# A change to a kernel

A Trainium2 kernel in Tile for eight cores. Each change is traced through the code before it is run; then its result is given, and at the end why.

## The inputs

From the reference program:

~~~python
kernel_name = 'mk_adj_seq_d2_adj_r2_edc3fb'
~~~

The reference program's inputs, by name, type and shape, before any split over the cores:

~~~text
x: bfloat16 [64, 128, 256]
adj: bfloat16 [64, 128, 128]
L0_gnn_Wq: bfloat16 [256, 256]
L0_gnn_bq: bfloat16 [256]
L0_gnn_Wk: bfloat16 [256, 256]
L0_gnn_bk: bfloat16 [256]
L0_gnn_Wv: bfloat16 [256, 256]
L0_gnn_bv: bfloat16 [256]
L0_gnn_Wo: bfloat16 [256, 256]
L0_gnn_bo: bfloat16 [256]
L0_gnn_g1: bfloat16 [256]
L0_gnn_b1: bfloat16 [256]
L0_gnn_g2: bfloat16 [256]
L0_gnn_b2: bfloat16 [256]
L0_gnn_Wf1: bfloat16 [256, 1024]
L0_gnn_bf1: bfloat16 [1024]
L0_gnn_Wf2: bfloat16 [1024, 256]
L0_gnn_bf2: bfloat16 [256]
L1_gnn_W1: bfloat16 [256, 256]
L1_gnn_a_src1: bfloat16 [8, 32]
L1_gnn_a_dst1: bfloat16 [8, 32]
L1_gnn_g1: bfloat16 [256]
L1_gnn_b1: bfloat16 [256]
L1_gnn_W2: bfloat16 [256, 256]
L1_gnn_a_src2: bfloat16 [1, 256]
L1_gnn_a_dst2: bfloat16 [1, 256]
L1_gnn_g2: bfloat16 [256]
L1_gnn_b2: bfloat16 [256]
~~~

## The kernel

This version passes the check below. Parts that the changes do not touch are left out, as marked.

~~~python
import math
import concourse.bass as bass
import concourse.tile as tile
from concourse import mybir
from concourse.libnrt import PhysicalAddress
from concourse.masks import make_identity
from concourse.replica_groups import get_dma_mask_from_physical, logical_to_physical_core_id
from concourse.kernels.custom_comms.operand import get_peer_info
BF = mybir.dt.bfloat16
F32 = mybir.dt.float32
AF = mybir.ActivationFunctionType
OP = mybir.AluOpType
# ... lines 13 to 15 left out
G = 8
NP = 4
D = 256
H = 8
# ... lines 20 to 25 left out
def kernel(tc, ins, outs):
# ... lines 27 to 29 left out
    with ExitStack() as ctx:
        ctx.enter_context(nc.allow_low_precision(reason="bf16 activations"))
        ctx.enter_context(nc.allow_non_contiguous_dma(reason="small"))
        cst = ctx.enter_context(tc.tile_pool(name="cst", bufs=1))
        wk = ctx.enter_context(tc.tile_pool(name="wk", bufs=2))
        w4 = ctx.enter_context(tc.tile_pool(name="w4", bufs=4))
        sm = ctx.enter_context(tc.tile_pool(name="sm", bufs=8))
        ps = ctx.enter_context(tc.tile_pool(name="ps", bufs=8, space=bass.MemoryType.PSUM))
        dr = ctx.enter_context(tc.tile_pool(name="dr", bufs=4, space=bass.MemoryType.DRAM))
        def mm():
            return ps.tile([128, 512], F32, name="mm")
        def mmb():
            return ps.tile([128, 1024], BF, name="mm")
        cur = {"load": None, "insts": []}
        NS = mybir.DependencyInfo(mybir.DependencyClass.NoSync, mybir.DependencyReason.DATA)
        def phase(table, after=()):
            ld = nc.scalar.preload_act_table_set(table)
            for i in cur["insts"] + list(after):
                tc.add_manual_dep(ld.ins, i.ins.name, NS, reason="table phase")
            cur["load"], cur["insts"] = ld, []
        def act(**kw):
            i = nc.scalar.activation(**kw)
            if kw["func"] in (AF.Exp, AF.Ln, AF.Gelu):
                tc.add_manual_dep(i.ins, cur["load"].ins.name, NS, reason="table phase")
                cur["insts"].append(i)
            return i
        EXPS, GELU = "natural_log_exp_and_others", "gelu_and_others"
        phase(EXPS)
        res = cst.tile([128, 2, NP * 512], BF, name="res")
        xs = cst.tile([128, G, D], BF, name="xs")
# ... lines 60 to 87 left out
        wk_ = wload("L0_gnn_Wk", D)
        nc.sync.dma_start(out=xs[:, 4:8], in_=xr[:, 4:8])
        wv = wload("L0_gnn_Wv", D)
        nc.sync.dma_start(out=adjs[:], in_=adj.rearrange("g p m -> p g m"))
        wo = wload("L0_gnn_Wo", D)
        rows = cst.tile([1, 6, 256], BF, name="rows")
        nc.sync.dma_start(out=rows[:, 0, :], in_=ins["L0_gnn_bo"][:].unsqueeze(0))
        nc.sync.dma_start(out=rows[:, 1, :], in_=ins["L0_gnn_bf2"][:].unsqueeze(0))
        vload(vecs[1])
        wf1 = wload("L0_gnn_Wf1", 1024)
        wf2 = wload("L0_gnn_Wf2", D, kt=8)
        w1x = cst.tile([128, 2, 264], BF, name="w1x")
        nc.sync.dma_start(out=w1x[:, :, 0:256], in_=ins["L1_gnn_W1"].rearrange("(k p) n -> p k n", p=128))
        w2x = cst.tile([128, 2, 257], BF, name="w2x")
        nc.sync.dma_start(out=w2x[:, :, 0:256], in_=ins["L1_gnn_W2"].rearrange("(k p) n -> p k n", p=128))
        nc.sync.dma_start(out=rows[:, 2, :], in_=ins["L1_gnn_a_src1"].rearrange("h k -> (h k)").unsqueeze(0))
        nc.sync.dma_start(out=rows[:, 3, :], in_=ins["L1_gnn_a_dst1"].rearrange("h k -> (h k)").unsqueeze(0))
        nc.sync.dma_start(out=rows[:, 4, :], in_=ins["L1_gnn_a_src2"][:])
        nc.sync.dma_start(out=rows[:, 5, :], in_=ins["L1_gnn_a_dst2"][:])
        ident = cst.tile([128, 128], BF, name="ident")
        make_identity(nc, ident[:])
        ones = cst.tile([128, 128], BF, name="ones")
        nc.gpsimd.memset(ones[:], 1.0)
# ... lines 111 to 116 left out
        cm1 = cst.tile([128, 1], F32, name="cm1")
        nc.gpsimd.memset(cm1[:], C1)
        pc = cst.tile([128, 64], F32, name="pc")
        def col(n, c):
            return pc[:, row[n] + c:row[n] + c + 1]
        def ln_stats(src, n, eps, act=act):
            st = sm.tile([128, n, 6], F32, name="lnst")
            mv = sm.tile([128, n, 2], F32, name="lnmv")
            for i, a in enumerate(src):
                nc.vector.bn_stats(out=st[:, i, :], in_=a)
            for i in range(n):
                nc.vector.bn_aggr(out=mv[:, i, :], in_=st[:, i, :])
            rs = sm.tile([128, n], F32, name="lnrs")
            act(out=rs[:], in_=mv[:, :, 1], func=AF.Ln, bias=eps[:], scale=1.0)
            act(out=rs[:], in_=rs[:], func=AF.Exp, scale=-0.5)
            nm = sm.tile([128, n], F32, name="lnnm")
            nc.vector.scalar_tensor_tensor(out=nm[:], in0=mv[:, :, 0], scalar=-1.0, in1=rs[:], op0=OP.mult, op1=OP.mult)
            return rs, nm
# ... lines 135 to 152 stand in the diff
            pt = mmb()
            v = pt[:].rearrange("p (c t) -> p c t", c=2)
            for c in range(2):
                for i in range(n):
                    nc.tensor.transpose(v[:, c, i * 128:(i + 1) * 128], xn[:, i, c * 128:(c + 1) * 128], ident[:])
            for c in range(2):
                affine(engs[c], dst[:, c, :], v[:, c, 0:n * 128], col(gname, c), col(bname, c))
        def affine(e, dst, src, sc, bi):
            if e == "a":
                act(out=dst, in_=src, func=AF.Identity, bias=bi, scale=sc if sc is not None else 1.0)
            elif sc is None:
                nc.vector.tensor_scalar(out=dst, in0=src, scalar1=bi, scalar2=None, op0=OP.add)
            else:
                nc.vector.tensor_scalar(out=dst, in0=src, scalar1=sc, scalar2=bi, op0=OP.mult, op1=OP.add)
        def pcols(i):
            ptp = mmb()
            nc.tensor.transpose(ptp[:, 0:32], prms[i][:], ident[0:32, 0:32])
            nc.vector.tensor_copy(out=pc[:, 32 * i:32 * i + 32], in_=ptp[:, 0:32])
        pcols(0)
        qT = cst.tile([128, 2, 1024], BF, name="qT")
        kT = cst.tile([128, 2, 1024], BF, name="kT")
        V = cst.tile([128, G, H, 33], BF, name="V")
        nc.gpsimd.memset(V[:, :, :, 32:33], 1.0)
        m0 = cst.tile([128, G, 128], BF, name="m0")
        m1 = cst.tile([128, G, 128], BF, name="m1")
        bor = cst.tile([128, 256], BF, name="bor")
        bfr = cst.tile([128, 256], BF, name="bfr")
        def l0_proj(q):
# ... lines 181 to 234 stand in the diff
        hb = hid
        attn = cst.tile([128, G, D], BF, name="attn")
        attT = cst.tile([128, 2, 1024], BF, name="attT")
        Es = {}
        def l0_sc(p):
# ... lines 240 to 245 stand in the diff
                        for r_ in range(2):
                            rg = 2 * half + r_
                            rp = slice(32 * rg, 32 * rg + 32)
                            t = slice((g0 + j) * 128, (g0 + j + 1) * 128)
# ... lines 250 to 317 stand in the diff
        blk = cst.tile([48, 8, 128], BF, name="blk")
        sel = cst.tile([48, 8, 128], BF, name="sel")
        for o in (0, 32):
            nc.gpsimd.tensor_copy(out=blk[o:o + 16], in_=ident[o:o + 16, o:o + 8].unsqueeze(2).to_broadcast([16, 8, 128]))
            nc.gpsimd.tensor_copy(out=sel[o:o + 16], in_=ident[o:o + 16, o + 8:o + 16].unsqueeze(2).to_broadcast([16, 8, 128]))
# ... lines 323 to 351 stand in the diff
        snd = [cst.tile([128, 512], BF, name=f"snd{p}") for p in range(NP)]
        rts = {}
        def l1_a1(p):
# ... lines 355 to 388 stand in the diff
                for h in range(4):
# ... lines 390 to 466 stand in the diff
            nc.gpsimd.tensor_copy(out=wc[:, :, 17:18], in_=ws2[:, :, 0:1])
            sq = cst.tile([128, 2, 2, 18], BF, name="gsq")
            for k in range(2):
                for (lo, hi, gn, bn) in ((0, 16, "L1_gnn_g1", "L1_gnn_b1"), (16, 18, "L1_gnn_g2", "L1_gnn_b2")):
# ... lines 471 to 483 stand in the diff
            for (lo, hi, lim) in ((0, 8, 24.0), (8, 16, 70.0), (16, 17, 24.0), (17, 18, 70.0)):
# ... lines 485 to 510 stand in the diff
                    with tc.For_i(0, G, 1) as g:
                        slow(sl, g)
        joined = cst.tile([128, 1], BF, name="joined")
        nc.gpsimd.memset(res[:, 1, 0:1], 0.0)
        def slow(sl, g):
            A = nc.scalar.activation
            t = bass.ds(g * 128, 128)
            def norm(src, eps, gn, bn):
                rs, nm = ln_stats([src], 1, eps, A)
                xn = sl.tile([128, 1, D], BF, name="s_xn")
                normalize(nc.vector, xn[:, 0, :], src, rs, nm, 0)
                nT = sl.tile([128, 2, 128], BF, name="s_nT")
                transpose_affine(nT, xn, 1, gn, bn, "vv")
                return nT
            def soft(l, a, wgt, out, rhs):
                mx = sm.tile([128, 1], F32, name="s_mx")
                nc.vector.tensor_reduce(out=mx[:], in_=l[:], axis=AX.X, op=OP.max)
                nc.vector.tensor_scalar(out=mx[:], in0=mx[:], scalar1=-1.0, scalar2=None, op0=OP.mult)
                e = sl.tile([128, 128], F32, name="s_e")
                A(out=e[:], in_=l[:], func=AF.Exp, bias=mx[:], scale=1.0)
                z = sm.tile([128, 2], F32, name="s_z")
                nc.vector.tensor_reduce(out=z[:, 0:1], in_=e[:], axis=AX.X, op=OP.add)
                if wgt is not None:
                    nc.vector.tensor_tensor(out=e[:], in0=e[:], in1=wgt, op=OP.mult)
                    nc.vector.tensor_reduce(out=z[:, 1:2], in_=e[:], axis=AX.X, op=OP.add)
                    nc.vector.tensor_scalar(out=z[:, 0:1], in0=z[:, 0:1], scalar1=1e-6, scalar2=None, op0=OP.mult)
# ... lines 537 to 539 left out
                nc.vector.tensor_scalar(out=w[:], in0=e[:], scalar1=z[:, 0:1], scalar2=None, op0=OP.mult)
                pt = mmb()
                nc.tensor.transpose(pt[:, 0:128], w[:], ident[:])
                wT = sl.tile([128, 128], BF, name="s_wT")
                nc.vector.tensor_copy(out=wT[:], in_=pt[:, 0:128])
                n = rhs.shape[-1]
                o = mm()
# ... lines 547 to 549 left out
            a2 = sl.tile([128, 128], F32, name="s_a2")
            aw = sl.tile([128, 128], F32, name="s_aw")
            ag_ = sl.tile([128, 128], BF, name="s_ag")
            nc.vector.tensor_copy(out=ag_[:].unsqueeze(1), in_=adjs[:, bass.ds(g, 1), :])
            ag = ag_[:]
            Vg = sl.tile([128, H, 33], BF, name="s_V")
            nc.vector.tensor_copy(out=Vg[:].unsqueeze(1), in_=V[:, bass.ds(g, 1), :, :])
            xg = sl.tile([128, D], BF, name="s_xg")
# ... lines 558 to 570 left out
            pt = mmb()
            for c in range(2):
                nc.tensor.transpose(pt[:, c * 128:(c + 1) * 128], at[:, c * 128:(c + 1) * 128], ident[:])
            aT = sl.tile([128, 2, 128], BF, name="s_aT")
            nc.vector.tensor_copy(out=aT[:].rearrange("p c n -> p (c n)"), in_=pt[:, 0:256])
            o = mm()
            for k in range(2):
                nc.tensor.matmul(o[:, 0:256], lhsT=aT[:, k, :], rhs=wo[:, k, :], start=k == 0, stop=k == 1)
            hs = sl.tile([128, D], BF, name="s_h")
            nc.vector.tensor_tensor(out=hs[:], in0=o[:, 0:256], in1=xg[:], op=OP.add)
            nT = norm(hs[:], eps0, "L0_gnn_g2", "L0_gnn_b2")
            nc.vector.tensor_tensor(out=hs[:], in0=hs[:], in1=bfr[:], op=OP.add)
            gs = sl.tile([128, 8, 128], BF, name="s_g")
            for c in range(8):
                u = mm()
                for k in range(2):
                    nc.tensor.matmul(u[:, 0:128], lhsT=wf1[:, k, c * 128:(c + 1) * 128], rhs=nT[:, k, :], start=k == 0, stop=k == 1)
                A(out=gs[:, c, :], in_=u[:, 0:128], func=AF.Gelu, bias=pc[:, row["bf1"] + c:row["bf1"] + c + 1])
            o = mm()
            for c in range(8):
                nc.tensor.matmul(o[:, 0:256], lhsT=gs[:, c, :], rhs=wf2[:, c, :], start=c == 0, stop=c == 7)
            nc.vector.tensor_tensor(out=hs[:], in0=o[:, 0:256], in1=hs[:], op=OP.add)
            idf = sl.tile([128, 128], F32, name="s_id")
            nc.vector.tensor_copy(out=idf[:], in_=ident[:])
            def gat(w, src, gn, bn, nh, asrc, adst, dst):
                nT = norm(src, eps1, gn, bn)
                o = mm()
                for k in range(2):
                    nc.tensor.matmul(o[:, 0:256], lhsT=nT[:, k, :], rhs=w[:, k, 0:256], start=k == 0, stop=k == 1)
                hh = sl.tile([128, D], BF, name="s_hh")
                nc.vector.tensor_copy(out=hh[:], in_=o[:, 0:256])
                st = sl.tile([128, 2, nh], F32, name=f"s_st{nh}")
                tb = sl.tile([128, D], F32, name="s_tb")
                for i, av in enumerate((asrc, adst)):
                    nc.vector.tensor_tensor(out=tb[:], in0=o[:, 0:256], in1=av, op=OP.mult)
                    nc.vector.tensor_reduce(out=st[:, i, :], in_=tb[:].rearrange("p (h d) -> p h d", h=nh), axis=AX.X, op=OP.add)
                dd = D // nh
                for h in range(nh):
                    nc.vector.tensor_copy(out=l[:], in_=st[:, 1, h:h + 1].to_broadcast([128, 128]))
                    p = mm()
                    nc.tensor.matmul(p[:, 0:128], lhsT=l[:], rhs=idf[:], start=True, stop=True)
                    u = sl.tile([128, 128], F32, name="s_u")
                    nc.vector.tensor_scalar(out=u[:], in0=p[:, 0:128], scalar1=st[:, 0, h:h + 1], scalar2=None, op0=OP.add)
                    nc.vector.scalar_tensor_tensor(out=u[:], in0=u[:], scalar=0.2, in1=u[:], op0=OP.mult, op1=OP.max)
                    nc.vector.tensor_tensor(out=u[:], in0=u[:], in1=ag, op=OP.add)
                    soft(u, None, None, at[:, h * dd:(h + 1) * dd], hh[:, h * dd:(h + 1) * dd])
                nc.vector.tensor_tensor(out=dst, in0=at[:], in1=src, op=OP.add)
            x4s = sl.tile([128, D], BF, name="s_x4")
            gat(w1x, hs[:], "L1_gnn_g1", "L1_gnn_b1", H, abs_[:, 0, :], abs_[:, 1, :], x4s[:])
# ... lines 620 to 686 stand in the diff
        outv = out.rearrange("(r c g) p d -> c p r g d", r=8, c=NP)
        with tc.collective(replica_groups=[list(range(8))], shared_outs=[recv[:]], sems=NP) as cc:
            for k in range(NP):
                for arm in tc.SwitchCoreId([ET.Pool, ET.SP], n=128):
                    r = arm.logical % 8
                    dst = logical_to_physical_core_id(arm.logical - r)
                    if r == 0:
                        if k == 0:
                            cc.wait_entry_barrier(synchronizes=[recv[:]])
                        cnt = sum(bin(get_dma_mask_from_physical(logical_to_physical_core_id(arm.logical + q), dst)).count("1") for q in range(1, 8))
                        nc.sync.dma_start(out=outv[k, :, 0], in_=snd[k][:].rearrange("p (g d) -> p g d", g=2))
                        cc.wait_inc(cc.sems[k], cnt, acquire=[recv[:, k]])
                        for q in range(1, 8):
                            nc.sync.dma_start(out=outv[k, :, q], in_=recv[:, k, q, :].rearrange("p (g d) -> p g d", g=2))
                    else:
                        info = get_peer_info(arm.pa, PhysicalAddress.from_phys(dst, node_id=arm.pa.node_id))
                        cc.remote_dma(recv[:, k, r, :], snd[k][:], remote_sem=cc.sems[k], pid=info.peer_pid, routing_id=info.peer_routing_id, dma_engine_mask=info.peer_dma_mask)
~~~

## The check

Each version is built for the chip and then run in the instruction-level simulator with its race detector on. The run must end, and the outputs must be finite and agree with the reference within bounds. A version can fail by a data race, a semaphore race, a deadlock, NaN or inf, wrong values, a read of memory that it has not written, or a refusal by the build. The simulator fills memory that was never written with NaN and refuses most reads of bytes that still belong to an earlier tile. Tile gives a tile its slot at its first write; tiles of one tag take their slots in the order in which the code first writes them, while other ready work may be reordered; a deadlock over slots is found when the kernel is built.

## Change 1, to the kernel above

~~~diff
--- before.py
+++ after.py
@@ -135,18 +135,40 @@
         def ln_steps(src, n, eps):
             st = sm.tile([128, n, 6], F32, name="lnst")
             mv = sm.tile([128, n, 2], F32, name="lnmv")
+            yield "V", 0.41 * n
             for i, a in enumerate(src):
                 nc.vector.bn_stats(out=st[:, i, :], in_=a)
             for i in range(n):
                 nc.vector.bn_aggr(out=mv[:, i, :], in_=st[:, i, :])
-            yield 0.42 * n + 0.15
+            yield "A", 0.45
             rs = sm.tile([128, n], F32, name="lnrs")
             act(out=rs[:], in_=mv[:, :, 1], func=AF.Ln, bias=eps[:], scale=1.0)
             act(out=rs[:], in_=rs[:], func=AF.Exp, scale=-0.5)
+            yield "V", 0.08
             nm = sm.tile([128, n], F32, name="lnnm")
             nc.vector.scalar_tensor_tensor(out=nm[:], in0=mv[:, :, 0], scalar=-1.0, in1=rs[:], op0=OP.mult, op1=OP.mult)
-            yield 0.9
             return rs, nm
+        def norm_steps(dst, src, rs, nm, n, e):
+            for i in range(n):
+                yield e, 0.26 if e == "V" else 0.53
+                normalize(nc.vector if e == "V" else nc.gpsimd, dst[:, i, :], src(i), rs, nm, i)
+        def tr_steps(dst, xn, n, gname, bname, engs):
+            pt = []
+            last = []
+            for c in range(2):
+                p_ = yield ("P", 0.11 * n) + (((last[0],),) if last else ())
+                if not pt:
+                    pt.append(mmb())
+                v = pt[0][:].rearrange("p (c t) -> p c t", c=2)
+                for i in range(n):
+                    nc.tensor.transpose(v[:, c, i * 128:(i + 1) * 128], xn[:, i, c * 128:(c + 1) * 128], ident[:])
+                last.append(p_)
+            out = []
+            for c in range(2):
+                o_ = yield ("A" if engs[c] == "a" else "V", (0.32 if engs[c] == "v" else 0.45) if n == 2 else (0.45 if engs[c] == "v" else 0.6), (last[c],))
+                affine(engs[c], dst[:, c, :], v[:, c, 0:n * 128], col(gname, c), col(bname, c))
+                out.append(o_)
+            return out
         def normalize(eng, dst, src, rs, nm, i):
             eng.tensor_scalar(out=dst, in0=src, scalar1=rs[:, i:i + 1], scalar2=nm[:, i:i + 1], op0=OP.mult, op1=OP.add)
         def transpose_affine(dst, xn, n, gname, bname, engs):
@@ -181,54 +203,61 @@
             gs = range(4 * q, 4 * q + 4)
             rs, nm = yield from ln_steps([xs[:, g, :] for g in gs], 4, eps0)
             xn = wk.tile([128, 4, D], BF, name="xn")
-            for i, g in enumerate(gs):
-                normalize(nc.vector, xn[:, i, :], xs[:, g, :], rs, nm, i)
-            yield 1.1
+            yield from norm_steps(xn, lambda i: xs[:, gs[i], :], rs, nm, 4, "V")
             nT = wk.tile([128, 2, 512], BF, name="nT")
-            transpose_affine(nT, xn, 4, "L0_gnn_g1", "L0_gnn_b1", "vv")
-            yield 1.6
+            n_ = yield from tr_steps(nT, xn, 4, "L0_gnn_g1", "L0_gnn_b1", "vv")
             sl = slice(512 * q, 512 * q + 512)
             for w, dst, b, es in ((wq, qT, "L0_gnn_bq", "aa"), (wk_, kT, "L0_gnn_bk", "vv")):
                 for c in range(2):
+                    p_ = yield "P", 0.85, n_
                     p = mm()
                     for k in range(2):
                         nc.tensor.matmul(p[:], lhsT=w[:, k, c * 128:(c + 1) * 128], rhs=nT[:, k, :], start=k == 0, stop=k == 1)
+                    yield ("A" if es[c] == "a" else "V"), 0.6, (p_,)
                     affine(es[c], dst[:, c, sl], p[:], None, col(b, c))
-                    yield 0.5
             for i in range(0, 4, 2):
+                p_ = yield "P", 0.85, n_
                 p = mm()
                 for j in range(2):
                     for k in range(2):
                         nc.tensor.matmul(p[:, j * 256:(j + 1) * 256], lhsT=nT[:, k, (i + j) * 128:(i + j + 1) * 128], rhs=wv[:, k, :], start=k == 0, stop=k == 1)
                 g = 4 * q + i
+                yield "A", 0.48, (p_,)
                 act(out=V[:, g:g + 2, :, 0:32], in_=p[:].rearrange("p (g h d) -> p g h d", g=2, h=H), func=AF.Copy)
-                yield 0.5
         def masks():
+            yield "P", 0.9
             pt = mmb()
             for g in range(G):
                 nc.tensor.transpose(pt[:, g * 128:(g + 1) * 128], adjs[:, g, :], ident[:])
             aT = pt[:].rearrange("p (g n) -> p g n", g=G)
             ew = w4.tile([128, 2, G, 128], BF, name="R")
             e0, w0 = ew[:, 0], ew[:, 1]
+            yield "A", 1.0
             act(out=e0, in_=aT, func=AF.Exp, bias=cm0[:], scale=2.0)
+            yield "V", 0.6
             nc.vector.tensor_scalar(out=w0, in0=aT, scalar1=0.75, scalar2=0.25, op0=OP.mult, op1=OP.add)
+            yield "A", 1.0
+            act(out=m1[:], in_=aT, func=AF.Exp, bias=cm1[:], scale=1.0)
+            yield "V", 0.6
             nc.vector.tensor_tensor(out=m0[:], in0=e0, in1=w0, op=OP.mult)
-            act(out=m1[:], in_=aT, func=AF.Exp, bias=cm1[:], scale=1.0)
         def rowbias():
             bvB = cst.tile([128, 2, 128], BF, name="bvB")
+            yield "V", 0.28
             for c in range(2):
                 nc.vector.tensor_copy(out=bvB[:, c, :], in_=col("L0_gnn_bv", c).to_broadcast([128, 128]))
+            yield "P", 0.8
             p = mm()
             nc.tensor.matmul(p[:, 0:256], lhsT=ones[0:1, :], rhs=rows[:, 0, :], start=True, stop=False)
             for k in range(2):
                 nc.tensor.matmul(p[:, 0:256], lhsT=bvB[:, k, :], rhs=wo[:, k, :], start=False, stop=k == 1)
+            nc.tensor.matmul(p[:, 256:512], lhsT=ones[0:1, :], rhs=rows[:, 1, :], start=True, stop=True)
+            yield "A", 0.27
             act(out=bor[:], in_=p[:, 0:256], func=AF.Copy)
-            p2 = mm()
-            nc.tensor.matmul(p2[:, 0:256], lhsT=ones[0:1, :], rhs=rows[:, 1, :], start=True, stop=True)
-            act(out=bfr[:], in_=p2[:, 0:256], func=AF.Copy)
-        def resid(q):
-            for p in (2 * q, 2 * q + 1):
-                nc.gpsimd.tensor_tensor(out=xb[:, 2 * p:2 * p + 2], in0=xs[:, 2 * p:2 * p + 2], in1=bor[:].unsqueeze(1).to_broadcast([128, 2, D]), op=OP.add)
+            yield "A", 0.27
+            act(out=bfr[:], in_=p[:, 256:512], func=AF.Copy)
+        def resid(p):
+            yield "G", 1.1
+            nc.gpsimd.tensor_tensor(out=xb[:, 2 * p:2 * p + 2], in0=xs[:, 2 * p:2 * p + 2], in1=bor[:].unsqueeze(1).to_broadcast([128, 2, D]), op=OP.add)
         rD = cst.tile([128, G, H], F32, name="rD")
         xb = xs
         hid = cst.tile([128, G, D], BF, name="hid")
@@ -240,6 +269,7 @@
             g0 = 2 * p
             E = w4.tile([128, 2, 2, 2, 2, 128], BF, name="R")
             for half in range(2):
+                p_ = yield "P", 0.5, ()
                 sc = [mm(), mm()]
                 for c in range(2):
                     for j in range(2):
@@ -250,68 +280,80 @@
                             o = (c * 2 + j) * 128
                             nc.tensor.matmul(sc[r_][:, o:o + 128], lhsT=kT[rp, c, t], rhs=qT[rp, c, t], start=True, stop=True)
                 for r_ in range(2):
+                    yield "A", 0.48, (p_,)
                     act(out=E[:, half, r_].rearrange("p c g n -> p (c g n)"), in_=sc[r_][:], func=AF.Exp, scale=INV)
-                yield 1.2
             Es[p] = E
         def l0_attn(p):
             g0 = 2 * p
             E = Es.pop(p)
             for half in range(2):
+                e_ = yield "V", 0.6, ()
                 Ev = E[:, half].rearrange("p r c g n -> p (r c) (g n)")
                 nc.vector.tensor_tensor(out=Ev, in0=Ev, in1=m0[:, g0:g0 + 2, :].rearrange("p g n -> p (g n)").unsqueeze(1).to_broadcast([128, 4, 256]), op=OP.mult)
-            yield 1.4
+            d_ = []
             for j in range(2):
                 g = g0 + j
+                p_ = yield "P", 0.25, (e_,)
                 o = mm()
                 ov = o[:, 0:264].rearrange("p (h d) -> p h d", h=H)
                 for h in range(H):
                     nc.tensor.matmul(ov[:, h, :], lhsT=E[:, (h % 4) // 2, h % 2, h // 4, j, :], rhs=V[:, g, h, :], start=True, stop=True)
+                r_ = yield "V", 0.12, (p_,)
                 rd = rD[:, g, :]
                 nc.vector.reciprocal(out=rd, in_=ov[:, :, 32])
+                d_.append((yield "V", 0.34, (r_,)))
                 nc.vector.tensor_tensor(out=attn[:, g, :].rearrange("p (h d) -> p h d", h=H), in0=ov[:, :, 0:32], in1=rd.unsqueeze(2).to_broadcast([128, H, HD]), op=OP.mult)
-            yield 1.3
+            yield "P", 0.43, d_
             pt = mmb()
             v = pt[:].rearrange("p (c t) -> p c t", c=2)
             for c in range(2):
                 for j in range(2):
                     nc.tensor.transpose(v[:, c, j * 128:(j + 1) * 128], attn[:, g0 + j, c * 128:(c + 1) * 128], ident[:])
-            act(out=attT[:, :, g0 * 128:(g0 + 2) * 128], in_=v[:, :, 0:256], func=AF.Copy)
-            yield 0.8
+            yield ATTT, 0.33 if ATTT == "V" else 0.48
+            if ATTT == "V":
+                nc.vector.tensor_copy(out=attT[:, :, g0 * 128:(g0 + 2) * 128], in_=v[:, :, 0:256])
+            else:
+                act(out=attT[:, :, g0 * 128:(g0 + 2) * 128], in_=v[:, :, 0:256], func=AF.Copy)
+            yield "P", 0.85
             o = mm()
             for j in range(2):
                 for k in range(2):
                     nc.tensor.matmul(o[:, j * 256:(j + 1) * 256], lhsT=attT[:, k, (g0 + j) * 128:(g0 + j + 1) * 128], rhs=wo[:, k, :], start=k == 0, stop=k == 1)
+            yield "V", 0.6
             nc.vector.tensor_tensor(out=hid[:, g0:g0 + 2, :], in0=o[:].rearrange("p (g d) -> p g d", g=2), in1=xb[:, g0:g0 + 2, :], op=OP.add)
-            yield 1.6
         h2T = cst.tile([128, 2, 1024], BF, name="h2T")
         def ffn_ln(p):
             g0 = 2 * p
             rs, nm = yield from ln_steps([hid[:, g0 + j, :] for j in range(2)], 2, eps0)
             xn = w4.tile([128, 2, D], BF, name="xn2")
-            for j in range(2):
-                normalize(nc.vector if p >= 2 else nc.gpsimd, xn[:, j, :], hid[:, g0 + j, :], rs, nm, j)
-            yield 1.2
-            transpose_affine(h2T[:, :, g0 * 128:(g0 + 2) * 128], xn, 2, "L0_gnn_g2", "L0_gnn_b2", "va")
+            yield from norm_steps(xn, lambda j: hid[:, g0 + j, :], rs, nm, 2, NORM2[p])
+            yield from tr_steps(h2T[:, :, g0 * 128:(g0 + 2) * 128], xn, 2, "L0_gnn_g2", "L0_gnn_b2", "va")
+        def ffn_bias(p):
+            g0 = 2 * p
+            yield "G", 1.1
             nc.gpsimd.tensor_tensor(out=hb[:, g0:g0 + 2, :], in0=hid[:, g0:g0 + 2, :], in1=bfr[:].unsqueeze(1).to_broadcast([128, 2, D]), op=OP.add)
-            yield 1.3
         gT = cst.tile([128, 8, 1024], BF, name="gT")
         def ffn_up(q):
             sl = slice(512 * q, 512 * q + 512)
             for c in range(8):
+                p_ = yield "P", 0.75, ()
                 u = mm()
                 for k in range(2):
                     nc.tensor.matmul(u[:], lhsT=wf1[:, k, c * 128:(c + 1) * 128], rhs=h2T[:, k, sl], start=k == 0, stop=k == 1)
+                yield "A", 0.58, (p_,)
                 act(out=gT[:, c, sl], in_=u[:], func=AF.Gelu, bias=pc[:, row["bf1"] + c:row["bf1"] + c + 1])
-                yield 0.57
         x3 = hid
         def ffn_down(p):
             g0 = 2 * p
-            o = mm()
             for j in range(2):
-                for c in range(8):
-                    nc.tensor.matmul(o[:, j * 256:(j + 1) * 256], lhsT=gT[:, c, (g0 + j) * 128:(g0 + j + 1) * 128], rhs=wf2[:, c, :], start=c == 0, stop=c == 7)
+                for cc_ in range(0, 8, 4):
+                    p_ = yield "P", 0.65, ()
+                    if j == 0 and cc_ == 0:
+                        o = mm()
+                    for c in range(cc_, cc_ + 4):
+                        nc.tensor.matmul(o[:, j * 256:(j + 1) * 256], lhsT=gT[:, c, (g0 + j) * 128:(g0 + j + 1) * 128], rhs=wf2[:, c, :], start=c == 0, stop=c == 7)
+            yield "V", 0.6, (p_,)
             nc.vector.tensor_tensor(out=x3[:, g0:g0 + 2, :], in0=o[:].rearrange("p (g d) -> p g d", g=2), in1=hb[:, g0:g0 + 2, :], op=OP.add)
-            yield 2.6
         ws2 = cst.tile([128, 2, 128], BF, name="ws2")
         wst = cst.tile([128, 2, 48], BF, name="wst")
         nc.gpsimd.memset(wst[:], 0.0)
@@ -323,29 +365,33 @@
         abs_ = cst.tile([128, 4, 256], BF, name="abs")
         def l1_weights():
             for i in range(2):
+                p_ = yield "P", 0.45, ()
                 ab = mm()
                 nc.tensor.matmul(ab[:], lhsT=ones[0:1, :], rhs=rows[:, 2 + 2 * i:4 + 2 * i, :].rearrange("p a f -> p (a f)"), start=True, stop=True)
+                a_ = yield "A", 0.48, (p_,)
                 act(out=abs_[:, 2 * i:2 * i + 2].rearrange("p a f -> p (a f)"), in_=ab[:], func=AF.Copy)
-            yield 1.5
             tmp = w4.tile([128, 4, 2, 256], BF, name="R")
             red = cst.tile([128, 2, 2, 8], F32, name="wred")
             red2 = cst.tile([128, 2, 2], F32, name="wred2")
+            g_ = []
             for i in range(4):
                 w = w1x if i < 2 else w2x
+                g_.append((yield "G", 1.1))
                 nc.gpsimd.tensor_tensor(out=tmp[:, i], in0=w[:, :, 0:256], in1=abs_[:, i, :].unsqueeze(1).to_broadcast([128, 2, 256]), op=OP.mult)
-            yield 5.0
             for i in range(2):
+                yield "V", 0.6, (g_[i],)
                 nc.vector.tensor_reduce(out=red[:, i], in_=tmp[:, i].rearrange("p k (h d) -> p k h d", h=H), axis=AX.X, op=OP.add)
+                yield "V", 0.6, (g_[2 + i],)
                 nc.vector.tensor_reduce(out=red2[:, i], in_=tmp[:, 2 + i], axis=AX.X, op=OP.add)
-            yield 2.8
-            nc.vector.tensor_copy(out=w1x[:, :, 256:264], in_=red[:, 1])
+            yield "G", 0.5
+            nc.gpsimd.tensor_copy(out=w1x[:, :, 256:264], in_=red[:, 1])
             for o in (0, 32):
-                nc.vector.tensor_copy(out=wst[:, :, o:o + 8], in_=red[:, 1])
-                nc.vector.tensor_copy(out=wst[:, :, o + 8:o + 16], in_=red[:, 0])
-            nc.vector.tensor_copy(out=w2x[:, :, 256:257], in_=red2[:, 1].unsqueeze(2))
+                nc.gpsimd.tensor_copy(out=wst[:, :, o:o + 8], in_=red[:, 1])
+                nc.gpsimd.tensor_copy(out=wst[:, :, o + 8:o + 16], in_=red[:, 0])
+            yield "G", 0.5
+            nc.gpsimd.tensor_copy(out=w2x[:, :, 256:257], in_=red2[:, 1].unsqueeze(2))
             for k in range(2):
-                nc.vector.tensor_copy(out=ws2[:, k, :], in_=red2[:, 0, k:k + 1].to_broadcast([128, 128]))
-            yield 1.0
+                nc.gpsimd.tensor_copy(out=ws2[:, k, :], in_=red2[:, 0, k:k + 1].to_broadcast([128, 128]))
         H1 = cst.tile([128, G, H, 33], BF, name="H1")
         H2 = cst.tile([128, G, 257], BF, name="H2")
         x4 = attn
@@ -355,34 +401,36 @@
             g0 = 2 * p
             rs, nm = yield from ln_steps([x3[:, g0 + j, :] for j in range(2)], 2, eps1)
             xn = w4.tile([128, 2, D], BF, name="xn3")
-            for j in range(2):
-                normalize(nc.gpsimd, xn[:, j, :], x3[:, g0 + j, :], rs, nm, j)
-            yield 1.2
+            yield from norm_steps(xn, lambda j: x3[:, g0 + j, :], rs, nm, 2, NORM3[p])
             nT = w4.tile([128, 2, 256], BF, name="nT3")
-            transpose_affine(nT, xn, 2, "L1_gnn_g1", "L1_gnn_b1", "aa")
-            yield 1.3
+            n_ = yield from tr_steps(nT, xn, 2, "L1_gnn_g1", "L1_gnn_b1", TR3)
+            p_ = yield "P", 0.43, n_
             sr = mm()
             for k in range(2):
                 nc.tensor.matmul(sr[0:48, 0:256], lhsT=wst[:, k, :], rhs=nT[:, k, :], start=k == 0, stop=k == 1)
+            yield "A", 0.27, (p_,)
             rt = w4.tile([48, 256], BF, name="rt")
             act(out=rt[:], in_=sr[0:48, 0:256], func=AF.Copy)
-            yield 0.6
+            rts[p] = rt
             for j in range(2):
+                p_ = yield "P", 0.44, n_
                 hp = mm()
                 for k in range(2):
                     nc.tensor.matmul(hp[:, 0:264], lhsT=nT[:, k, j * 128:(j + 1) * 128], rhs=w1x[:, k, :], start=k == 0, stop=k == 1)
+                yield "A", 0.07, (p_,)
                 act(out=H1[:, g0 + j, :, 32], in_=hp[:, 256:264], func=AF.Exp)
+                yield "V", 0.34
                 nc.vector.tensor_tensor(out=H1[:, g0 + j, :, 0:32], in0=hp[:, 0:256].rearrange("p (h d) -> p h d", h=H),
                                         in1=H1[:, g0 + j, :, 32:33].to_broadcast([128, H, HD]), op=OP.mult)
-            yield 1.2
-            rts[p] = rt
         def l1_a2(p):
             g0 = 2 * p
             rt = rts[p]
             R = w4.tile([128, 2, 8, 128], BF, name="R")
             kp = [slice(32 * j, 32 * j + 16) for j in range(2)]
+            e_ = {}
             for hh in range(2):
                 hs = slice(4 * hh, 4 * hh + 4)
+                p_ = yield "P", 1.0, ()
                 bs = [mm(), mm()]
                 for j in range(2):
                     nc.tensor.matmul(bs[j][:], lhsT=rt[kp[j], j * 128:(j + 1) * 128], rhs=blk[kp[j], hs, :].rearrange("p h n -> p (h n)"), start=True, stop=False)
@@ -390,77 +438,90 @@
                     for j in range(2):
                         nc.tensor.matmul(bs[j][:, h * 128:(h + 1) * 128], lhsT=sel[kp[j], 4 * hh + h, :], rhs=rt[kp[j], j * 128:(j + 1) * 128], start=False, stop=h == 3)
                 for j in range(2):
+                    e_[j, hh] = yield "A", 0.48, (p_,)
                     act(out=R[:, j, hs].rearrange("p h n -> p (h n)"), in_=bs[j][:], func=AF.Exp, scale=-0.8)
-                yield 1.3
+            m_ = []
             for j in range(2):
+                yield "V", 0.34, (e_[j, 0], e_[j, 1])
                 nc.vector.tensor_scalar(out=R[:, j], in0=R[:, j], scalar1=1.0, scalar2=None, op0=OP.max)
+                m_.append((yield "V", 0.6))
                 nc.vector.tensor_tensor(out=R[:, j], in0=R[:, j], in1=m1[:, g0 + j, :].unsqueeze(1).to_broadcast([128, 8, 128]), op=OP.mult)
-                yield 1.0
             for j in range(2):
                 g = g0 + j
+                yield "P", 0.25, (m_[j],)
                 o = mm()
                 ov = o[:, 0:264].rearrange("p (h d) -> p h d", h=H)
                 for h in range(H):
                     nc.tensor.matmul(ov[:, h, :], lhsT=R[:, j, h, :], rhs=H1[:, g, h, :], start=True, stop=True)
+                yield "V", 0.12
                 rd = sm.tile([128, H], F32, name="rd1")
                 nc.vector.reciprocal(out=rd[:], in_=ov[:, :, 32])
+                yield "V", 0.34
                 t = w4.tile([128, H, HD], BF, name="att1")
                 nc.vector.tensor_tensor(out=t[:], in0=ov[:, :, 0:32], in1=rd[:].unsqueeze(2).to_broadcast([128, H, HD]), op=OP.mult)
-                nc.gpsimd.tensor_tensor(out=x4[:, g, :], in0=t[:].rearrange("p h d -> p (h d)"), in1=x3[:, g, :], op=OP.add)
-                yield 1.2
+                yield X4E, 0.63 if X4E == "G" else 0.2
+                (nc.gpsimd if X4E == "G" else nc.vector).tensor_tensor(out=x4[:, g, :], in0=t[:].rearrange("p h d -> p (h d)"), in1=x3[:, g, :], op=OP.add)
         def l1_b(p):
             g0 = 2 * p
             rs, nm = yield from ln_steps([x4[:, g0 + j, :] for j in range(2)], 2, eps1)
             xn = w4.tile([128, 2, D], BF, name="xn4")
-            for j in range(2):
-                normalize(nc.gpsimd, xn[:, j, :], x4[:, g0 + j, :], rs, nm, j)
-            yield 1.2
+            yield from norm_steps(xn, lambda j: x4[:, g0 + j, :], rs, nm, 2, NORM4[p])
             nT = w4.tile([128, 2, 256], BF, name="nT4")
-            transpose_affine(nT, xn, 2, "L1_gnn_g2", "L1_gnn_b2", "aa")
-            yield 1.3
+            n_ = yield from tr_steps(nT, xn, 2, "L1_gnn_g2", "L1_gnn_b2", TR4)
+            p_ = yield "P", 0.43, n_
             vp = mm()
             for k in range(2):
                 nc.tensor.matmul(vp[:, 0:256], lhsT=ws2[:, k, :], rhs=nT[:, k, :], start=k == 0, stop=k == 1)
+            v_ = yield "A", 0.27, (p_,)
             V2 = w4.tile([128, 2, 128], BF, name="V2")
             act(out=V2[:].rearrange("p g n -> p (g n)"), in_=vp[:, 0:256], func=AF.Exp, scale=-0.8)
-            yield 0.5
             A2 = sm.tile([128, 2], F32, name="A2")
             C2 = sm.tile([128, 2], F32, name="C2")
             R = w4.tile([128, 2, 128], BF, name="R2")
+            r_ = []
             for j in range(2):
+                p_ = yield "P", 0.44, n_
                 hp = mm()
                 for k in range(2):
                     nc.tensor.matmul(hp[:, 0:257], lhsT=nT[:, k, j * 128:(j + 1) * 128], rhs=w2x[:, k, :], start=k == 0, stop=k == 1)
+                a_ = yield "A", 0.12, (p_,)
+                act(out=C2[:, j:j + 1], in_=hp[:, 256:257], func=AF.Exp, scale=-0.8)
                 act(out=A2[:, j:j + 1], in_=hp[:, 256:257], func=AF.Exp)
-                act(out=C2[:, j:j + 1], in_=hp[:, 256:257], func=AF.Exp, scale=-0.8)
+                yield "V", 0.17, (a_, v_)
+                nc.vector.tensor_scalar(out=R[:, j, :], in0=V2[:, j, :], scalar1=C2[:, j:j + 1], scalar2=1.0, op0=OP.mult, op1=OP.max)
+                r_.append((yield "A", 0.37, (a_,)))
                 act(out=H2[:, g0 + j, 0:256], in_=hp[:, 0:256], func=AF.Copy, scale=A2[:, j:j + 1])
+                r_.append((yield "G", 0.13, (a_,)))
                 nc.gpsimd.tensor_copy(out=H2[:, g0 + j, 256:257], in_=A2[:, j:j + 1])
-                nc.vector.tensor_scalar(out=R[:, j, :], in0=V2[:, j, :], scalar1=C2[:, j:j + 1], scalar2=1.0, op0=OP.mult, op1=OP.max)
-            yield 1.0
+            r_.append((yield "V", 0.2))
             nc.vector.tensor_tensor(out=R[:], in0=R[:], in1=m1[:, g0:g0 + 2, :], op=OP.mult)
             for j in range(2):
                 g = g0 + j
+                yield "P", 0.22, r_
                 o = mm()
                 nc.tensor.matmul(o[:, 0:257], lhsT=R[:, j, :], rhs=H2[:, g, :], start=True, stop=True)
+                yield "V", 0.5
                 rd = sm.tile([128, 1], F32, name="rd2")
                 nc.vector.reciprocal(out=rd[:], in_=o[:, 256:257])
                 nc.vector.scalar_tensor_tensor(out=res[:, 0, p * 512 + j * 256:p * 512 + (j + 1) * 256], in0=o[:, 0:256], scalar=rd[:], in1=x4[:, g, :], op0=OP.mult, op1=OP.add)
-                yield 0.8
+            yield "V", 0.22
+            select(p)
         gv = []
         viol = cst.tile([128, 4], BF, name="viol")
         cnt = cst.tile([128, 4], F32, name="cnt")
         nc.vector.memset(cnt[:], 0.0)
         def guard_weights():
+            yield "G", 4.0
             av = adjs[:].rearrange("p g m -> p (g m)")
             far = w4.tile([128, G * 128], BF, name="R")
             nc.gpsimd.tensor_scalar(out=far[:], in0=av, scalar1=-2.35, scalar2=None, op0=OP.add)
             nc.gpsimd.tensor_tensor(out=far[:], in0=far[:], in1=far[:], op=OP.mult)
-            yield 4.5
+            yield "V", 1.3
             mx = cst.tile([128, 1], F32, name="gmx")
             nc.vector.tensor_reduce(out=mx[:], in_=far[:], axis=AX.X, op=OP.max)
             nc.vector.tensor_scalar(out=mx[:], in0=mx[:], scalar1=2.65 * 2.65, scalar2=None, op0=OP.is_le)
             nc.vector.tensor_scalar(out=cnt[:, 1:2], in0=mx[:], scalar1=-1.0, scalar2=1.0, op0=OP.mult, op1=OP.add)
-            yield 2.6
+            yield "G", 1.6
             wc = cst.tile([128, 2, 18], BF, name="gwc")
             nc.gpsimd.tensor_copy(out=wc[:, :, 0:16], in_=wst[:, :, 0:16])
             nc.gpsimd.tensor_copy(out=wc[:, :, 16:17], in_=w2x[:, :, 256:257])
@@ -471,13 +532,13 @@
                     nc.gpsimd.tensor_scalar(out=sq[:, k, 0, lo:hi], in0=wc[:, k, lo:hi], scalar1=col(gn, k), scalar2=None, op0=OP.mult)
                     nc.gpsimd.tensor_scalar(out=sq[:, k, 1, lo:hi], in0=wc[:, k, lo:hi], scalar1=col(bn, k), scalar2=None, op0=OP.mult)
                 nc.gpsimd.tensor_tensor(out=sq[:, k, 0], in0=sq[:, k, 0], in1=sq[:, k, 0], op=OP.mult)
-            yield 1.6
+            yield "P", 0.1
             p = mm()
             for k in range(2):
                 nc.tensor.matmul(p[0:1, 0:36], lhsT=ones[:, 0:1], rhs=sq[:, k].rearrange("p a c -> p (a c)"), start=k == 0, stop=k == 1)
             bd = cst.tile([1, 3, 18], F32, name="gbd")
             nc.vector.tensor_copy(out=bd[:, 0:2].rearrange("p a c -> p (a c)"), in_=p[0:1, 0:36])
-            yield 0.6
+            yield "V", 1.2
             nc.vector.tensor_tensor(out=bd[:, 1], in0=bd[:, 1], in1=bd[:, 1], op=OP.mult)
             nc.vector.tensor_scalar(out=bd[:, 1], in0=bd[:, 1], scalar1=21.0, scalar2=None, op0=OP.mult)
             nc.vector.scalar_tensor_tensor(out=bd[:, 0], in0=bd[:, 0], scalar=1.05 * 256, in1=bd[:, 1], op0=OP.mult, op1=OP.add)
@@ -485,26 +546,25 @@
                 nc.vector.tensor_scalar(out=bd[:, 2, lo:hi], in0=bd[:, 0, lo:hi], scalar1=lim * lim, scalar2=None, op0=OP.is_le)
             nc.vector.tensor_reduce(out=cnt[0:1, 2:3], in_=bd[:, 2], axis=AX.X, op=OP.add)
             nc.vector.tensor_scalar(out=cnt[0:1, 2:3], in0=cnt[0:1, 2:3], scalar1=-1.0, scalar2=18.0, op0=OP.mult, op1=OP.add)
-            yield 1.5
         def guard():
+            yield "V", 0.6
             dv = rD[:].rearrange("p g h -> p (g h)")
             t0 = cst.tile([128, 64], F32, name="gt0")
             nc.vector.tensor_scalar(out=t0[:], in0=dv, scalar1=1e25, scalar2=None, op0=OP.is_le)
             nc.vector.scalar_tensor_tensor(out=t0[:], in0=dv, scalar=1e-25, in1=t0[:], op0=OP.is_ge, op1=OP.mult)
             nc.vector.tensor_reduce(out=cnt[:, 0:1], in_=t0[:], axis=AX.X, op=OP.add)
             nc.vector.tensor_scalar(out=cnt[:, 0:1], in0=cnt[:, 0:1], scalar1=-1.0, scalar2=64.0, op0=OP.mult, op1=OP.add)
-            yield 0.8
+            yield "V", 0.1
             nc.vector.tensor_copy(out=viol[:], in_=cnt[:])
-            yield 0.3
+            yield "P", 0.1
             p2 = mm()
             nc.tensor.matmul(p2[0:1, 0:4], lhsT=ones[:, 0:1], rhs=viol[:], start=True, stop=True)
-            yield 0.4
+            yield "V", 0.2
             tot = cst.tile([1, 1], F32, name="gtot")
             nc.vector.tensor_reduce(out=tot[:], in_=p2[0:1, 0:4], axis=AX.X, op=OP.add)
             flg = cst.tile([1, 1], mybir.dt.int32, name="flg")
             nc.vector.tensor_scalar(out=flg[:], in0=tot[:], scalar1=0.5, scalar2=None, op0=OP.is_gt)
             gv.append(nc.values_load(flg[0:1, 0:1], min_val=0, max_val=1))
-            yield 0.5
         def guarded():
             with tc.tile_pool(name="sl", bufs=1) as sl:
                 with tc.If(gv[0] > 0, preferred_fallthrough_block=False):
@@ -620,67 +680,98 @@
             gat(w2x, x4s[:], "L1_gnn_g2", "L1_gnn_b2", 1, abs_[:, 2, :], abs_[:, 3, :], res[:, 1, bass.ds(g * 256, 256)])
         def select(p):
             return nc.vector.tensor_copy(out=snd[p][:].unsqueeze(1), in_=res[:, bass.ds(gv[0], 1), p * 512:(p + 1) * 512])
-        import heapq
-        def one(f, *a):
+        ATTT, X4E = "V", "G"
+        NORM2, NORM3, NORM4 = "GGVV", "GGGG", "GGGG"
+        TR3 = TR4 = "aa"
+        def one(f, *a, eng="V", cost=0.0):
             def g():
+                yield eng, cost
                 f(*a)
-                yield 0.0
             return g
         def merge(streams):
-            done, heap, waiting, n = {}, [], list(streams), 0
+            free = {"P": 0.0, "A": 0.0, "V": 0.0, "G": 0.0}
+            done, active, waiting = {}, [], list(streams)
+            def advance(st):
+                try:
+                    d = st["g"].send(st["id"])
+                except StopIteration:
+                    return False
+                st["next"] = d
+                deps = [st["id"]] if len(d) == 2 else list(d[2])
+                st["ready"] = max([st["t0"]] + [st["ops"][x] + (0.06 if st["eng"][x] == d[0] else 0.22) for x in deps if x is not None])
+                return True
             def release():
-                nonlocal n
-                for st in list(waiting):
-                    name, f, args, start, after = st
-                    if all(x in done for x in after):
-                        waiting.remove(st)
-                        t = max([start] + [done[x] for x in after])
-                        heapq.heappush(heap, (t, n, name, f(*args)))
-                        n += 1
+                again = True
+                while again:
+                    again = False
+                    for st in list(waiting):
+                        if all(x in done for x in st[4]):
+                            waiting.remove(st)
+                            o = {"name": st[0], "prio": st[1], "g": st[2](*st[3]), "id": None, "ops": {}, "eng": {}, "n": 0,
+                                 "t0": max([0.0] + [done[x] + 0.2 for x in st[4]])}
+                            if advance(o):
+                                active.append(o)
+                            else:
+                                done[o["name"]] = o["t0"]
+                                again = True
             release()
-            while heap:
-                t, i, name, g = heapq.heappop(heap)
-                try:
-                    heapq.heappush(heap, (t + next(g), i, name, g))
-                except StopIteration:
-                    done[name] = t
+            while active:
+                def key(o):
+                    e = o["next"][0]
+                    st = max(o["ready"], free[e]) if e != "*" else max([o["ready"]] + list(free.values()))
+                    return (round(st / TICK), o["prio"], st)
+                o = min(active, key=key)
+                e, c = o["next"][0], o["next"][1]
+                if e == "*":
+                    st = max([o["ready"]] + list(free.values()))
+                    for x in free:
+                        free[x] = st + c
+                else:
+                    st = max(o["ready"], free[e])
+                    free[e] = st + c
+                i = o["n"]
+                o["n"] += 1
+                o["ops"][i] = st + c
+                o["eng"][i] = e
+                o["id"] = i
+                if not advance(o):
+                    active.remove(o)
+                    done[o["name"]] = max(o["ops"].values())
                     release()
-            assert not waiting, waiting
+            assert not waiting, [x[0] for x in waiting]
+            return done
+        TICK = 0.12
         def branch(table):
             guarded()
             phase(table, after=[nc.vector.tensor_copy(out=joined[:], in_=res[:, 1, 0:1])])
-        def lag(f, d):
-            def g(*a):
-                yield d
-                yield from f(*a)
-            return g
         S = []
-        S.append(("proj0", l0_proj, (0,), 0, []))
-        S.append(("proj1", l0_proj, (1,), 3, []))
-        S.append(("masks", one(masks), (), 4, []))
-        S.append(("rowbias", one(rowbias), (), 7, []))
-        S.append(("resid0", one(resid, 0), (), 0, ["proj0", "rowbias"]))
-        S.append(("resid1", one(resid, 1), (), 0, ["proj1", "rowbias"]))
-        S.append(("pcols1", one(pcols, 1), (), 10, []))
-        S.append(("w1", l1_weights, (), 9, ["pcols1"]))
-        S.append(("gw", guard_weights, (), 0, ["w1"]))
+        def add(name, prio, f, args=(), after=()):
+            S.append((name, prio, f, args, list(after)))
+        add("proj0", 0, l0_proj, (0,))
+        add("proj1", 4, l0_proj, (1,))
+        add("masks", 3, masks)
+        add("rowbias", 5, rowbias)
+        add("pcols1", 6, one(pcols, 1, eng="P", cost=0.1), (), ["proj1"])
+        add("w1", 20, l1_weights, (), ["proj1"])
+        add("gw", 21, guard_weights, (), ["w1", "pcols1"])
         for p in range(NP):
             q = p // 2
-            S.append((f"sc{p}", l0_sc, (p,), 8 + 2.2 * p, [f"proj{q}"]))
-            S.append((f"attn{p}", l0_attn, (p,), 8 + 2.2 * p + 2 * q, [f"sc{p}", "masks", f"resid{q}"]))
-            S.append((f"ln{p}", ffn_ln, (p,), 0, [f"attn{p}", "pcols1"] + (["expsA"] if q else [])))
-            S.append((f"down{p}", ffn_down, (p,), 0, [f"up{q}"] + ([f"down{p - 1}"] if p % 2 else [])))
-            S.append((f"a1{p}", lag(l1_a1, 2.5 * p), (p,), 0, [f"down{p}", "w1", "expsB"]))
-            S.append((f"a2{p}", l1_a2, (p,), 0, [f"a1{p}", "expsB"]))
-            S.append((f"b{p}", l1_b, (p,), 0, [f"a2{p}", "expsB"]))
-            S.append((f"sel{p}", one(select, p), (), 0, [f"b{p}"]))
-        S.append(("geluA", one(phase, GELU), (), 0, ["sc0", "sc1", "sc2", "sc3", "ln0", "ln1"]))
-        S.append(("up0", ffn_up, (0,), 0, ["geluA"]))
-        S.append(("expsA", one(phase, EXPS), (), 0, ["up0"]))
-        S.append(("guard", guard, (), 0, ["attn3", "gw"]))
-        S.append(("geluB", one(branch, GELU), (), 0, ["ln2", "ln3", "guard"]))
-        S.append(("up1", ffn_up, (1,), 0, ["geluB"]))
-        S.append(("expsB", one(phase, EXPS), (), 0, ["up1"]))
+            add(f"res{p}", 8, resid, (p,), [f"proj{q}", "rowbias"])
+            add(f"sc{p}", 5 + p, l0_sc, (p,), [f"proj{q}"] + ([f"attn{p - 3}"] if p == 3 else []))
+            add(f"attn{p}", 5 + p, l0_attn, (p,), [f"sc{p}", "masks", f"res{p}"])
+            add(f"ln{p}", 5 + p, ffn_ln, (p,), [f"attn{p}", "pcols1"] + (["expsA"] if q else []))
+            add(f"hb{p}", 15, ffn_bias, (p,), [f"ln{p}"])
+            add(f"down{p}", 10 + p, ffn_down, (p,), [f"up{q}", f"hb{p}"] + ([f"down{p - 1}"] if p % 2 else []))
+            add(f"a1{p}", 10 + p, l1_a1, (p,), [f"down{p}", "w1", "expsB"])
+            add(f"a2{p}", 10 + p, l1_a2, (p,), [f"a1{p}", "expsB"])
+            add(f"b{p}", 10 + p, l1_b, (p,), [f"a2{p}", "expsB"])
+        add("geluA", 0, one(phase, GELU, eng="A", cost=1.3), (), ["sc0", "sc1", "sc2", "sc3", "ln0", "ln1"])
+        add("up0", 1, ffn_up, (0,), ["geluA"])
+        add("expsA", 0, one(phase, EXPS, eng="A", cost=1.3), (), ["up0"])
+        add("guard", 2, guard, (), ["attn0", "attn1", "attn2", "attn3", "gw"])
+        add("geluB", 0, one(branch, GELU, eng="*", cost=1.5), (), ["ln2", "ln3", "guard", "down0", "down1"])
+        add("up1", 1, ffn_up, (1,), ["geluB"])
+        add("expsB", 0, one(phase, EXPS, eng="A", cost=1.3), (), ["up1"])
         with tc.manual_schedule(engines={ET.PE, ET.Activation, ET.DVE, ET.Pool}):
             merge(S)
         recv = cst.tile([128, NP, 8, 512], BF, name="recv")
~~~

### Trace

1. Hunks in order, no judgement.
 - `ln_steps`: yields now stand before each op and carry engine and cost; new `norm_steps`, `tr_steps` (one `mmb()` bank, two transpose steps, two affines).
 - `l0_proj`, `masks`, `rowbias`, `resid`: re-stepped; `m1` now written before `m0`; `rowbias` uses one PSUM tile, columns 0:256 and 256:512; `resid` per pair p.
 - `l0_sc`, `l0_attn`: re-stepped, tag "R"; the attT copy moves to DVE.
 - `ffn_ln` split, with in-place `hb` in `ffn_bias`; `ffn_up`; `ffn_down` in four PE steps over one bank.
 - `l1_weights`: small copies move to Pool.
 - `l1_a1`, `l1_a2`, `l1_b`: re-stepped, `select` joins `l1_b`.
 - guards: re-stepped.
 - `merge`: list scheduler over four engine clocks, new `after` lists.

2. Does the generator protocol hold? `advance` sends the previous op's id and receives the next descriptor. The first send is `None` and runs only to the first yield, where no instruction stands (`rowbias` only calls `cst.tile`). The last op is emitted by the send that raises `StopIteration`; the stream's `done` is set afterwards, so `after` means every instruction of that stream is already emitted. Ids stay valid across `yield from`, since the sends go through. `yield ("P", 0.11 * n) + (((last[0],),) if last else ())` yields a 2-tuple first and then ("P", cost, (id,)). `n_`, `d_` and `r_` are lists, accepted by `list(d[2])`. `g_[2 + i]` is read after four appends. Closed.

3. Can `merge` stop with waiting streams? sc3 needs attn0, which needs sc0, masks and res0; res0 needs proj0 and rowbias. geluA needs sc0 to sc3, ln0, ln1; up0, expsA, ln2, ln3 follow; guard needs attn0 to attn3 and gw; gw needs w1 and pcols1. geluB adds down0, down1, which need up0 and hb0, hb1. No cycle.

4. Emission order decides which value a read gets, so the aliased buffers matter.
 - `xb = xs`: res{p} follows proj{q}, whose bn_stats and normalize are the unmodified readers of xs. Closed by `[f"proj{q}", "rowbias"]`.
 - `hb = hid`: the in-place add is after ln{p}, and down{p} names hb{p}.
 - `x4 = attn`: x4 is written in a2, long after attn's transposes.
 - `pc`: columns for ln and gw follow pcols1. `rowbias` reads bv without pcols1; the passing order (start 7 against 10) did so too, and the row map is left out. Nothing printed moves it after or before differently.
 - w1 drops pcols1, but `l1_weights` calls no `col`.
 - m0, m1: attn names masks, and a2 follows through down and ln. `rts[p]` is set before a1 ends.
 - guard reads all of rD; its list now names all four attn streams, and `gv` is filled before geluB, hence before `select` in l1_b via expsB.

5. Activation tables. An Exp emitted under the Gelu load would need a further table load, since the Trainium skill says (Activation LUTs) that a pass of the compiler back end puts a load before every activation that needs one. At geluA the Exp users are proj (done through sc), masks (done through attn0), sc0 to sc3, ln0, ln1: all named or implied. ln2 and ln3 wait for expsA and geluB waits for them; a1, a2, b wait for expsB. Work left running beside Gelu uses Copy or Identity, which that page places in every set.

6. Slots: with emission order fixed per engine, a slot wait is safe whenever the tile it needs has had its last reader emitted earlier. Tag "R", 4 slots: ew, E0 to E3, tmp, far, then R0 to R3.
 - masks has no `after` and prio 3; its PE step is ready at 0. proj1's projection takes far longer, so m0 (last reader of ew) is emitted before sc2 and w1 can start. Suspicion: tmp on Pool ahead of res0 with all slots taken? At worst the holders then are E0, E1, E2, leaving one for tmp.
 - E3: `[f"attn{p - 3}"] if p == 3` means E0's matmuls are emitted. Holders E1, E2, tmp, then E3: four.
 - far follows w1, so tmp's reductions are emitted. Holders are E1 to E3 at most, plus far.
 - R0 to R3 come after expsB, thus after attn3 and gw; four live, four slots. Closed.

7. Tag "mm", 8 banks. Each stream emits the evacuation before its next allocation, so it holds at most two (sc, a2 with `bs`) and otherwise one. Early: sc0 2, sc1 2, proj1 1, masks 1, rowbias 1 make 7. With proj1 over, sc2 takes 2, w1 1, pcols1 1; the paper sum with masks and rowbias is 10, but those two have prio 3 and 5 and are ready from the start, so they are gone, leaving 8 at most. When sc0 becomes attn0 the total falls. Late: four p streams at 2 each make 8; a p still in `down` holds 1. tr_steps and ffn_down hold a bank over several PE steps, counted as one. No ninth tile appears on this estimate; the exact early sequence depends on costs, so a small doubt remains.

8. Other tags. xn2, xn3, nT3, rt, xn4, nT4, V2, R2: four allocations in four slots. att1 has eight, but each stream emits the x4 add before its next one, so four at most. wk xn and nT: two for two. sm tags have 8 slots against about four to six live streams.

9. `rowbias` in one bank: the first group at 0:256 runs start to stop, then a start at 256:512. The Trainium skill (PSUM) says the new start clears bits over the bank but not data, and no matmul goes back to columns 0:256. The later ACT reads see both results.

10. Accumulation in `ffn_down`: j=0 runs c 0 to 3 then 4 to 7, with start at c=0 and stop at c=7; j=1 opens only after j=0 closes. PE work of other streams between the steps goes to other banks, because the live tile keeps its bank.

11. Engine legality. Pool copies in `l1_weights` read `red`, `red2` and write wst, w1x, w2x, ws2, all SBUF. Pool `norm_steps` reads SBUF xn sources. The DVE attT copy reads one PSUM tensor and writes SBUF bf16. "va" affines read one bank from DVE and ACT; dependency tracking serializes same-bank pairs on different engines. The G steps touch no PSUM.

12. Branch: geluB is placed when only hb2 or hb3 could remain, so no half-open PSUM group crosses the conditional. Its inputs (xb, V, adjs, abs_, bfr, w1x) are all emitted. With gv[0] at 0, `select` on snd[p] reads res[:, 0] columns just written in its own stream.

13. Weighing: no certain fault was found. The riskiest new access is E3's slot in tag "R", closed by the added attn0 dependency. The remaining risk is an unforeseen slot cycle in "mm" from the freer interleaving. The forecast is that the version passes.

Verdict before the run: it passes the check (chance of passing: 84 in 100).

### Result

The version passed the check.

## Why change 1 passed

A near version deadlocked:

~~~text
concourse.bass_interp.DeadlockException: Deadlock detected!
Tile mm_879 (needed by I-851, BassTileConditionalBlock from kernel.py::570) is waiting for a slot of tag 'mm' (without tag= or offset=, a tile's tag is its name) of pool 'ps' (bufs=8); only 1 of that tag's slots is held (by mm_834), but this control-flow block can't start until as many are free as its body uses.
If the tiles on a line above must be live at the same time, raise bufs= for their tag or give some of them another tag.
Core 0, ins I-1419, BassTilePoolBoundary (release boundary of pool sl) from kernel.py::569 deadlocked waiting for instruction I-1048, InstMatmult from kernel.py::628 to complete in instruction I-1419
[cut]
~~~

From that version to this one:

~~~diff
--- before.py
+++ after.py
@@ -770,5 +770,5 @@
         add("expsA", 0, one(phase, EXPS, eng="A", cost=1.3), (), ["up0"])
         add("guard", 2, guard, (), ["attn0", "attn1", "attn2", "attn3", "gw"])
-        add("geluB", 0, one(branch, GELU, eng="*", cost=1.5), (), ["ln2", "ln3", "guard"])
+        add("geluB", 0, one(branch, GELU, eng="*", cost=1.5), (), ["ln2", "ln3", "guard", "down0", "down1"])
         add("up1", 1, ffn_up, (1,), ["geluB"])
         add("expsB", 0, one(phase, EXPS, eng="A", cost=1.3), (), ["up1"])
~~~

The place where this could most easily have broken is the conditional block that `branch` emits through `guarded()`, under tag `mm` of pool `ps` with `bufs=8`. The message states the rule: a control-flow block "can't start until as many are free as its body uses". The body, `slow`, allocates many `mm` tiles.

The near version let geluB start after `["ln2", "ln3", "guard"]`. Nothing then placed down0 and down1 before the block. `ffn_down` takes its bank at its first PE step and releases it only after the DVE add, three further PE steps and one more yield later. A down stream could therefore be split by the block: matmuls ahead of it, the rest and the add behind it in the fixed order of `manual_schedule`. The block waits for the bank, and the bank's release waits behind the block. The message shows one slot held, by mm_834, with the block waiting. The message names no stream, but the `after` lists leave no other holder: through ln2, ln3 and guard every other stream that takes an `mm` tile has either ended before geluB or must wait for it. down1 also waits for down0, so one held slot is what a split down stream gives, and the only differing line adds exactly `"down0", "down1"`.

With those names in the list, `merge` emits geluB only after both streams have ended, so their adds precede the block. down2 and down3 need up1, which follows geluB.

On a chip. No chip run of this version is shown, and a pass in the simulator leaves that open.

The trace in hindsight. Step 12 decided it, in one clause: "no half-open PSUM group crosses the conditional". It did not state that the block needs as many free slots as its body uses, and step 13 named tag "R" and E3 as the riskiest access instead, though the near run broke at the block over `mm`.

Step 6 does not establish "Holders are E1 to E3 at most, plus far". gw waits on w1 and pcols1 alone, so the printed `after` lists do not order it behind attn0, and E0 may still hold a slot. The count of three E tiles stands all the same, because sc3 waits for attn0 and so E0 and E3 do not need slots together.

Step 7's count of `mm` holders is an estimate resting on costs, not a proof; the pass settles that doubt for this build. Step 4's bv column rests on a left-out row map.

To carry over. When streams are interleaved by hand around a Tile conditional, check that, unless as many slots of the tag stay free as the body uses, every stream holding a slot of a tag the body uses has emitted its releasing read before the block, or starts after it.
